# A change to a kernel

A Trainium2 kernel in raw Bass. Each change is traced through the code before it is run; then its result is given, and at the end why.

## The inputs

From the reference program:

~~~python
kernel_name = 'mk_cond_resid_d2_seqx_r2_08221c'
_drawn_inputs = setup_inputs
def setup_inputs(seed: int=0):
    np.random.seed(seed)
    _w = jnp.asarray
    def _rec_inputs():
        import jax
        import jax.numpy as jnp
        _rk = jax.random.key(seed)
        x = -0.0003929 + 0.9999 * jax.random.normal(jax.random.fold_in(_rk, 1), (4, 1024, 1024), jnp.float32)
        _lenS = 1024 - jax.random.randint(jax.random.fold_in(_rk, 7), (4,), 0, max(1, 1024 // 4) + 1, jnp.int32)
        _lenS2 = 1024 - jax.random.randint(jax.random.fold_in(_rk, 8), (4,), 0, max(1, 1024 // 4) + 1, jnp.int32)
        cond_2048 = 0.00782532 + 1.00527 * jax.random.normal(jax.random.fold_in(_rk, 11), (4, 1024), jnp.float32)
        return (x, cond_2048)
    x, cond_2048 = _rec_inputs()
    def _L0_cond_setup():
        import jax, jax.numpy as jnp
        import numpy as np
        HEADS = 16
        EPS = 1e-06
        def _rms_norm(x, g):
            xf = x.astype(jnp.float32)
            y = xf * jax.lax.rsqrt(jnp.mean(xf * xf, axis=-1, keepdims=True) + EPS)
            return y.astype(x.dtype) * g
        key = jax.random.key(seed)
        ks = jax.random.split(key, 6)
        b, n, dim, emb_dim = (4, 1024, 1024, 1024)
        d_head = dim // HEADS
        return {'x': jax.random.normal(ks[0], (b, n, dim), jnp.float32), 'emb': jax.random.normal(ks[1], (b, 1, emb_dim), jnp.float32), 'W_emb': jax.random.normal(ks[2], (emb_dim, 2 * dim), jnp.float32) * emb_dim ** (-0.5), 'b_emb': jnp.zeros((2 * dim,), jnp.float32), 'g_norm': jnp.ones((dim,), jnp.float32), 'W_qkv': jax.random.normal(ks[3], (dim, 3 * dim), jnp.float32) * dim ** (-0.5), 'g_q': jnp.ones((d_head,), jnp.float32), 'g_k': jnp.ones((d_head,), jnp.float32), 'W_out': jax.random.normal(ks[4], (dim, dim), jnp.float32) * dim ** (-0.5)}
    _L0_cond_all = _L0_cond_setup()
    _L0_cond_in = {k: v for k, v in _L0_cond_all.items() if k in ('W_emb', 'b_emb', 'g_norm', 'W_qkv', 'g_q', 'g_k', 'W_out')}
    del _L0_cond_all
    def _L1_cond_setup():
        import jax, jax.numpy as jnp
        import numpy as np
        key = jax.random.key(seed)
        k1, k2, k3 = jax.random.split(key, 3)
        B, L, D, K = (4, 2048, 1024, 4)
        x = jax.random.normal(k1, (B, L, D), dtype=jnp.float32)
        w = jax.random.normal(k2, (K, 1, D), dtype=jnp.float32) * 0.1
        b = jax.random.normal(k3, (D,), dtype=jnp.float32) * 0.1
        return {'x': x, 'w': w, 'b': b}
    _L1_cond_all = _L1_cond_setup()
    _L1_cond_in = {k: v for k, v in _L1_cond_all.items() if k in ('b',)}
    del _L1_cond_all
    return {'x': x, 'cond_2048': cond_2048, 'L0_cond_W_emb': _L0_cond_in['W_emb'], 'L0_cond_b_emb': _L0_cond_in['b_emb'], 'L0_cond_g_norm': _L0_cond_in['g_norm'], 'L0_cond_W_qkv': _L0_cond_in['W_qkv'], 'L0_cond_g_q': _L0_cond_in['g_q'], 'L0_cond_g_k': _L0_cond_in['g_k'], 'L0_cond_W_out': _L0_cond_in['W_out'], 'L1_cond_b': _L1_cond_in['b']}
def setup_inputs(seed=0):
    import zlib
    import numpy as np
    out = dict(_drawn_inputs(seed))
    spreads = {'L0_cond_b_emb': (0.0, 0.1),
     'L0_cond_g_norm': (1.0, 0.578),
     'L0_cond_g_q': (1.0, 0.6),
     'L0_cond_g_k': (1.0, 0.6)}
    factors = {}
    for name, (base, spread) in spreads.items():
        noise = np.random.default_rng([zlib.crc32(name.encode()), seed]).standard_normal(out[name].shape)
        drawn = base * np.exp(spread * noise) if base else spread * noise
        out[name] = jnp.asarray(drawn.astype(out[name].dtype))
    for name, factor in factors.items():
        out[name] = (out[name] * factor).astype(out[name].dtype)
    return out
~~~

## The kernel

This version passes the check below. Parts that the changes do not touch are left out, as marked.

~~~python
from contextlib import ExitStack
import numpy as np
import concourse.bass as bass
from concourse import mybir
P = 128
F32 = mybir.dt.float32
F16 = mybir.dt.float16
U32 = mybir.dt.uint32
I32 = mybir.dt.int32
ALU = mybir.AluOpType
ACT = mybir.ActivationFunctionType
AX = mybir.AxisListType
RMAX = bass.bass_isa.ReduceOp.max
EPS = 1e-6
DH = 64
# ... lines 16 to 18 left out
QKV_DOWN = 2.0 ** -16
# ... lines 20 to 23 left out
def need(eng, sem, count):
    if isinstance(count, int) and count <= 0:
        return
    eng.wait_ge(sem, count)
def dims(x, W_qkv):
    B, N, D = x.shape
    K = D // P
    assert N == D and K == 8 and B >= 3 and W_qkv.shape == (D, 3 * D)
    return B, N, D, K
def bass_cond_attention_conv(nc, x, cond, W_emb, b_emb, g_norm, W_qkv, g_q, g_k, W_out, b_conv, out):
    B, N, D, K = dims(x, W_qkv)
    U = B * K
    with ExitStack() as ctx:
        def sb(name, shape, dt):
            return ctx.enter_context(nc.sbuf_tensor(name, shape, dt))
        const = dict(
            eye32=sb("eye32", [P, P], F32), eye16=sb("eye16", [P, P], F16),
# ... lines 41 to 45 left out
            carry=sb("carry", [P, U], F32),
            g_qk=sb("g_qk", [P, DH], F32),
            l_scale=sb("l_scale", [P, 1], F32),
            taps=sb("taps", [P, B, K], F32), conv_b=sb("conv_b", [P, K], F32),
# ... lines 50 to 53 left out
        o_dram = nc.dram_tensor("o_dram", [B * (K // 2) * K, P, 4 * P], F16, kind="Internal").ap()
# ... lines 55 to 57 left out
def prepare(nc, const, w_dram, mod_dram, x, cond, W_emb, b_emb, g_norm, W_qkv, g_q, g_k, W_out, b_conv):
    B, N, D, K = dims(x, W_qkv)
    NE = 2 * D // 512
    rows = B * K + 4 * K
    row_embb, row_g, row_cb = B * K, B * K + 2 * K, B * K + 3 * K
    with ExitStack() as ctx:
# ... lines 64 to 67 left out
        def sem(name):
            return ctx.enter_context(nc.semaphore(name))
# ... lines 70 to 169 left out
            nc.gpsimd.tensor_copy(const["eye16"][:], const["eye32"][:]).then_inc(eyed, 1)
# ... lines 171 to 175 left out
        def _(act):
            act.wait_ge(wo_scaled, 1)
            for c in range(K):
                nc.scalar.activation(const["wo"][:, c, 0, :], wo_raw[:, c, :], ACT.Copy,
                                     scale=wo_top[:, 3:4]).then_inc(wo_hi, 1)
            for c in range(K):
# ... lines 182 to 184 left out
                for j in range(3):
                    nc.scalar.activation(by_head(c, 0, j), raw_by_head(c, j), ACT.Copy,
                                         scale=wq_inv[:, c:c + 1]).then_inc(wq_hi, 1)
# ... lines 188 to 193 left out
            nc.tensor.transpose(ps_s[:, 0:rows], small[:], const["eye32"][0:rows, 0:rows]).then_inc(small_t, 1)
# ... lines 195 to 211 left out
        def _(v):
# ... lines 213 to 221 left out
            nc.vector.tensor_copy(smallT[:], ps_s[:, 0:rows]).then_inc(small_c, 1)
# ... lines 223 to 308 left out
            step(nc.vector.tensor_copy(const["taps"][:], smallT[:, 0:B * K].rearrange("p (b c) -> p b c", c=K)))
            step(nc.vector.tensor_scalar(const["taps"][:, B - 1, :], const["taps"][:, B - 1, :], 1.0, None, ALU.add))
            step(nc.vector.tensor_copy(const["conv_b"][:], smallT[:, row_cb:rows]))
def main(nc, const, w_dram, mod_dram, xn_dram, o_dram, x, W_qkv, out):
    B, N, D, K = dims(x, W_qkv)
    U = B * K
    NS = 2 * K
    HN = N // 2
    KH = K // 2
    NG = K // 2
    QG = 2 * P
    TAPS = B
    H = TAPS - 1
    INV_UP = 2.0 ** 22
    x_t = x.rearrange("b n d -> (b n) d")
    out_t = out.rearrange("b n d -> (b n) d")
    with ExitStack() as ctx:
# ... lines 326 to 329 left out
        def sem(name):
            return ctx.enter_context(nc.semaphore(name))
        w_sb = sb("w_sb", [P, K, 2, 6 * DH], F16)
        xn_sb = sb("xn_sb", [P, K, 2 * K, P], F16)
        stage = sb("stage", [P, 2, 2 * KH, 3 * DH], F32)
        x_in = sb("x_in", [P, D], F32)
# ... lines 336 to 345 left out
        oT = sb("oT", [P, QG], F32)
        oT_pair = sb("oT_pair", [P, 2, QG], F16)
        oT_in = sb("oT_in", [P, K, 2, QG], F16)
        xr = sb("xr", [P, 2, HN], F32)
        eye_x = sb("eye_x", [P, P], F32)
        one = sb("one", [P, 1], F32)
        y_now = sb("y_now", [P, 2], F32)
        yT = sb("yT", [P, 4, H + QG], F32)
        ends = sb("ends", [P, K, H], F32)
        acc = sb("acc", [P, 4, QG], F32)
        pair = sb("pair", [P, 2, D], F16)
        pairT = sb("pairT", [P, 2 * K, P], F16)
        rows = sb("rows", [P, 2, D], F32)
# ... lines 359 to 364 left out
        scores = psum("scores", [P, 2, N], F32)
        values = psum("values", [P, 512], F32)
        proj = psum("proj", [P, 2, 512], F32)
        misc = psum("misc", [P, 512], F32)
        gate = sem("gate")
        w_in = [sem(f"w_in{i}") for i in range(4)]
        xn_in = [sem(f"xn_in{i}") for i in range(K)]
# ... lines 372 to 378 left out
        x_mod = sem("x_mod")
        x_hi = sem("x_hi")
        x_lo = sem("x_lo")
        xT_in = sem("xT_in")
        x_st = sem("x_st")
        qkv_mm = sem("qkv_mm")
        qkv_ev = sem("qkv_ev")
        h_sq = sem("h_sq")
        h_ss = sem("h_ss")
# ... lines 388 to 391 left out
        h_lo = sem("h_lo")
        v_hi = sem("v_hi")
        v_lo = sem("v_lo")
        h_tr = sem("h_tr")
        h_ev = sem("h_ev")
# ... lines 397 to 400 left out
        exp_done = sem("exp_done")
# ... lines 402 to 413 left out
        o_hi = sem("o_hi")
        o_low = sem("o_low")
        o_st = sem("o_st")
# ... lines 417 to 423 stand in the diff
        op_mm = sem("op_mm")
        y_ev = sem("y_ev")
        halo = sem("halo")
        cv = sem("cv")
# ... lines 428 to 433 stand in the diff
            ((1, 3, 4), (2, 0, 4), (3, 0, 1)),
            ((3, 1, 4), (4, 0, 4)),
            ((5, 0, 4), (6, 0, 2)),
# ... lines 437 to 439 left out
        def in_units(unit, eng, load_rows=None):
            for u in range(U):
                if load_rows and u % K == 0 and u // K + 1 < B:
                    load_rows(u // K + 1)
# ... lines 444 to 457 stand in the diff
            return isinstance(u, int)
        @block.sync
        def _(sp):
# ... lines 461 to 467 left out
            def load_x(v):
                need(sp, x_lo, v)
                passed()
                sp.wait_ge(h_ss, 2 * (v - K) + 2)
                passed()
                sp.dma_start(x_in[:], x_t[bass.ds(v * P, P), :]).then_inc(x_ld, 16)
            def transpose_x(v, pair_, xT_, done):
                sp.wait_ge(x_lo, v + 1)
                passed()
                sp.dma_start_transpose(xT_, pair_.rearrange("p a n -> p (a n)")).then_inc(done, 16)
            def store_xn(v):
# ... lines 479 to 482 left out
                sp.dma_start(xn_dram[bass.ds(v - K, 1)].rearrange("a p n -> (a p) n"),
                             pairT[:].rearrange("p c n -> p (c n)")).then_inc(x_st, 16)
            def keep_xn(v):
                sp.wait_ge(xn_in[K - 1], 16 * (v // K + 1))
                sp.wait_ge(xT_in, 16 * (v - K))
                sp.sem_inc(xT_in, 16)
                sp.wait_ge(x_st, 16 * (v - K))
                sp.sem_inc(x_st, 16)
# ... lines 491 to 497 left out
            def load_xn(b, t):
                sp.wait_ge(qkv_mm, K * (b * K - 1) + t + 1)
                sp.wait_ge(x_st, 16 * ((b - 1) * K + t + 1))
                sp.dma_start(xn_sb[:, t].rearrange("p c n -> p (c n)"), xn_dram[(b - 1) * K + t]
                             ).then_inc(xn_in[t], 16)
# ... lines 503 to 509 left out
            def store_o(u, g):
                sp.wait_ge(o_low, NG * u + g + 1)
                passed()
                sp.dma_start(o_dram[bass.ds((u // K) * (NG * K) + g * K + u % K, 1)].rearrange("a p n -> (a p) n"),
                             oT_pair[:].rearrange("p s n -> p (s n)")).then_inc(o_st, 16)
            def load_oT(T):
                need(sp, op_mm, 2 * T)
                passed()
                sp.wait_ge(o_st, 16 * (NG * (T + K - 1) + 2))
                passed()
                sp.dma_start(oT_in[:].rearrange("p c s n -> p c (s n)"),
                             o_dram[bass.ds(T * (K // 2), K)].rearrange("c p n -> p c n")).then_inc(oT_ld, 16)
            def x_block(T, par):
                return x_t[bass.ds((T - par) * P, QG), par * HN:(par + 1) * HN].rearrange("(a p) n -> p a n", p=P)
            def load_xr(T, par):
                need(sp, op_mm, 2 * T)
                passed()
                sp.dma_start(xr[:], x_block(T, par)).then_inc(xr_ld, 16)
            def store_out(T, par, hh):
                sp.wait_ge(f_ev, 2 * T + hh + 1)
# ... lines 530 to 548 stand in the diff
                batch_ends = static(u) and u // K + 1 < B
                direct = batch_ends and u % K == K - 1
# ... lines 551 to 565 stand in the diff
                    if p == 1:
                        if begun:
                            store_o(u - 1, 2)
                        if outs and not last:
                            load_xr(T, par)
                    if p == 2:
                        if xs and direct:
                            transpose_x(v, pair, xn_sb[:, K - 1], xn_in[K - 1])
                        elif xs:
                            if begun:
                                sp.wait_ge(x_st, 16 * u)
                                passed()
                            transpose_x(v, pair, pairT[:], xT_in)
                    if p == 3:
                        if fins:
                            store_out(T - 1, 1 - par, 0)
                        if begun:
                            store_o(u - 1, 3)
                        if xs and direct:
                            keep_xn(v)
                        elif xs:
# ... lines 587 to 598 stand in the diff
                    if p == 6:
                        if xs and not (static(u) and v + 1 >= U):
                            load_x(v + 1)
                        if more:
                            load_w(w + 1, 2)
# ... lines 604 to 610 stand in the diff
            for v in range(K):
                sp.dma_start(first_x[v], x_t[v * P:(v + 1) * P, :]).then_inc(first_x_ld[v], 16)
                if v == 0:
# ... lines 614 to 616 left out
            for v in range(K):
                transpose_x(v, first_pair[v % 4], xn_sb[:, v], xn_in[v])
            for i in range(4):
                load_w(1, i)
            load_x(K)
# ... lines 622 to 645 stand in the diff
                need(pe, exp_done, slot(u, 2 * p))
                if p == 0:
                    pe.wait_ge(h_ev, 3 * u + 2)
                    pe.wait_ge(k_ev, u + 1)
                if p == KH:
                    pe.wait_ge(h_ev, 3 * u + 3)
# ... lines 652 to 661 left out
            def attend(u, g, par, part):
                n = NG * u + g
                if part == 0:
                    pe.wait_ge(inv_ev, n + 1)
                    if g == 0:
                        pe.wait_ge(v_lo, 2 * u + 2)
                    for i in range(4):
                        pe.wait_ge(pT_in[4 * (g % 2) + i], 16 * (2 * u + g // 2 + 1))
                for c in range(part * KH, (part + 1) * KH):
                    for i, j in ((0, 0), (1, 0), (0, 1)):
                        for h in range(2):
                            first = 4 * (g % 2) + h
# ... lines 674 to 690 left out
            def project(w, t, q0, q1, fins=None):
                if q0 == 0:
# ... lines 693 to 695 left out
                    if fins is not None and t < 2:
                        pe.wait_ge(y_ev, 2 * fins + t + 1)
                    if static(w) and w % K == 0:
                        pe.wait_ge(xn_in[t], 16 * (w // K + 1))
# ... lines 700 to 705 left out
                if q1 == 4:
                    last.then_inc(qkv_mm, 1)
            def stacks(w, hf, j, bank, free):
                pe.wait_ge(h_hi, 2 * w + hf + 1)
                pe.wait_ge(h_lo, 2 * w + hf + 1)
                need(pe, *free)
                f16_bank = bank.bitcast(F16).rearrange("p (a n) -> p a n", a=2)
                for a in range(2):
                    for t in range(KH):
# ... lines 715 to 749 stand in the diff
                last = u + 1 == U
                for p in range(K):
# ... lines 752 to 754 left out
                    elif p % 2 == 0 and begun:
# ... lines 756 to 766 left out
                    if outs and p >= 5 and not last:
                        free0 = ((oT_ld, 8 * (T - par) + 16), (xr_ld, 16 * (T + 1)), (eye_done, T - par + 2),
                                 (qkv_ev, K * w + 7) if qkv else (y_ev, 2 * T - 1))
                        free1 = ((h_ev, 3 * w + 2) if qkv else (y_ev, 2 * T),)
                        if p == 5:
                            out_product(T, par, 0, 0, oT_in, xr, free0)
# ... lines 773 to 788 stand in the diff
                    if fins and p == 1:
                        out_transposes(T - 1, 0, (k_ev, u + 1))
                    if fins and p == 4:
                        out_transposes(T - 1, 1, (f_ev, 2 * T - 1))
# ... lines 793 to 801 left out
            stacks(0, 0, 0, misc[:], (qkv_ev, 0))
            stacks(0, 0, 1, proj[:, 1, :], (qkv_ev, K))
            stacks(0, 1, 1, misc[:], (h_ev, 1))
# ... lines 805 to 825 stand in the diff
                s = 2 * p + h
                act.wait_ge(bias_done, slot(u, s) + 1)
                need(act, lo_done, slot(u, s) - 1)
                if s % 4 == 0:
                    need(act, inv_done, NG * u + s // 4 - 7)
                nc.scalar.activation(prob[:, h, :], scores[:, h, :], ACT.Exp, bias=bias[:, s:s + 1],
                                     scale=const["l_scale"][:, 0:1],
                                     accum_out=total[:, par * NS + s:par * NS + s + 1]).then_inc(exp_done, 1)
            def high(u, p, h):
                s = 2 * p + h
                act.wait_ge(exp_done, slot(u, s) + 1)
                need(act, pT_in[(s + 4) % 8], 16 * (2 * u + (s + 4) // 8))
                nc.scalar.activation(p_pair[:, s % 4, 0, :], prob[:, h, :], ACT.Copy).then_inc(hi_done, 1)
            def read_projection(w, t):
                hf = t // KH
                act.wait_ge(qkv_mm, K * w + t + 1)
# ... lines 842 to 844 left out
                nc.scalar.activation(stage[:, hf, 2 * (t % KH):2 * (t % KH) + 2, :],
                                     proj[:, t % 2, 0:6 * DH].rearrange("p (h n) -> p h n", h=2), ACT.Copy,
                                     scale=QKV_DOWN).then_inc(qkv_ev, 1)
            def squares(w, hf, free):
# ... lines 849 to 851 left out
                nc.scalar.activation(square[:].rearrange("p (t n) -> p t n", n=2 * DH),
                                     stage[:, hf, :, 0:2 * DH], ACT.Square).then_inc(h_sq, 1)
# ... lines 854 to 861 left out
            def high_values(w, par, hf):
                act.wait_ge(qkv_ev, K * w + (hf + 1) * KH)
                need(act, pv_done, NG * (w - 1))
                nc.scalar.activation(v_pair[:, par, 2 * KH * hf:2 * KH * (hf + 1), 0:DH],
                                     stage[:, hf, :, 2 * DH:3 * DH], ACT.Copy).then_inc(v_hi, 1)
            def read_stacks(w, par, hf, j, count, bank, done=h_ev):
                act.wait_ge(h_tr, 4 * w + count + 1)
                nc.scalar.activation(stack[:, par, 2 * j:2 * j + 2, hf * HN:(hf + 1) * HN],
                                     bank.bitcast(F16).rearrange("p (a n) -> p a n", a=2),
                                     ACT.Copy).then_inc(done, 1)
            def x_square(v, i, ring, buffer, loaded, dump, free):
                act.wait_ge(*loaded)
# ... lines 874 to 877 left out
            def x_high(v, buffer, pair_, free):
                act.wait_ge(x_mod, v + 1)
                need(act, *free)
                nc.scalar.activation(pair_[:, 0], buffer, ACT.Copy).then_inc(x_hi, 1)
            def inverse_rows(u, g):
                n = NG * u + g
                act.wait_ge(inv_tr, n + 1)
                need(act, all_mm, n)
                nc.scalar.activation(inv_row[:], inv_bank, ACT.Copy).then_inc(inv_ev, 1)
            def read_inverses(u, g):
                n = NG * u + g
                act.wait_ge(all_mm, n + 1)
                need(act, o_done, n)
                nc.scalar.activation(inv_all[:], values[:, QG:2 * QG], ACT.Copy,
                                     scale=1.0 / INV_UP).then_inc(all_ev, 1)
# ... lines 893 to 900 stand in the diff
                nc.scalar.activation(eye_x[:], const["eye32"][:], ACT.Copy,
                                     scale=y_now[:, 1:2]).then_inc(eye_done, 2)
# ... lines 903 to 915 stand in the diff
                last = u + 1 == U
                for p in range(K):
                    if last and p == 2:
# ... lines 919 to 927 stand in the diff
                        inverse_rows(u - 1, 3)
                    if p == 0:
                        if fins:
                            read_y(T - 1, T + par, 1)
# ... lines 932 to 1010 left out
            squares(0, 1, (h_ss, 1))
            read_stacks(0, 0, 0, 0, 0, misc[:])
            read_stacks(0, 0, 0, 1, 1, proj[:, 1, :])
            high_halves(0, 1)
            read_stacks(0, 0, 1, 1, 2, misc[:], k_ev)
# ... lines 1016 to 1037 stand in the diff
        def _(pool):
            def half_power(w, hf):
                pool.wait_ge(h_ms, 2 * w + hf + 1)
                need(pool, h_n, 2 * (2 * w + hf))
                nc.gpsimd.tensor_tensor(rs[:], ms[:], const["power"][:, 0:4 * KH], ALU.pow).then_inc(h_pw, 1)
            def half_low(w, hf):
# ... lines 1044 to 1049 left out
                last.then_inc(h_lo, 1)
            def low_values(w, par, hf):
                pool.wait_ge(v_hi, 2 * w + hf + 1)
                vp = v_pair[:, par, 2 * KH * hf:2 * KH * (hf + 1), :]
                nc.gpsimd.tensor_tensor(vp[:, :, DH:2 * DH], stage[:, hf, :, 2 * DH:3 * DH], vp[:, :, 0:DH],
                                        ALU.subtract).then_inc(v_lo, 1)
# ... lines 1056 to 1059 left out
                                        ALU.pow).then_inc(x_pw, 1)
            def x_low(v, buffer, pair_):
                pool.wait_ge(x_hi, v + 1)
# ... lines 1063 to 1069 stand in the diff
                for p in range(K):
                    if p == 0 and xs:
                        x_power(v, par, 2)
# ... lines 1073 to 1104 left out
        def _(dve):
# ... lines 1106 to 1114 left out
            def low(u, p, h):
                s = 2 * p + h
                dve.wait_ge(hi_done, slot(u, s) + 1)
                nc.vector.tensor_tensor(p_pair[:, s % 4, 1, :], prob[:, h, :], p_pair[:, s % 4, 0, :],
                                        ALU.subtract).then_inc(lo_done, 1)
            def read_keys(w, par):
                dve.wait_ge(h_tr, 4 * w + 3)
                nc.vector.tensor_copy(stack[:, par, 2:4, HN:2 * HN],
                                      misc[:].bitcast(F16).rearrange("p (a n) -> p a n", a=2)).then_inc(k_ev, 1)
            def sums(w, hf):
                n = 2 * w + hf
                dve.wait_ge(h_sq, n + 1)
                nc.vector.tensor_reduce(ms[:], square[:].rearrange("p (t d) -> p t d", d=DH), axis=AX.X,
                                        op=ALU.add).then_inc(h_ss, 1)
                dve.wait_ge(h_ss, n + 1)
# ... lines 1130 to 1151 left out
            def x_shift(v, buffer):
                dve.wait_ge(x_mul, v + 1)
                nc.vector.tensor_tensor(buffer, buffer, rows[:, 1], ALU.add).then_inc(x_mod, 1)
            def invert(u, g, par):
                n = NG * u + g
                dve.wait_ge(exp_done, slot(u, 4 * g) + 4)
# ... lines 1158 to 1164 left out
                nc.vector.scalar_tensor_tensor(out=inv_pair[:, g % 2, :, 2:4], in0=one_, scalar=INV_UP,
                                               in1=inv_pair[:, g % 2, :, 0:2], op0=ALU.mult,
                                               op1=ALU.subtract).then_inc(inv_done, 1)
            def scale_values(u, g):
# ... lines 1169 to 1172 left out
                nc.vector.tensor_tensor(oT[:], values[:, 0:QG], inv_all[:], ALU.mult).then_inc(o_done, 1)
            def set_scale(T):
                need(dve, y_ev, 2 * T)
                need(dve, eye_done, T)
                for i, name in enumerate(("y_scale", "back")):
                    nc.vector.tensor_scalar(y_now[:, i:i + 1], one[:], const[name][:, bass.ds(T, 1)], None,
                                            ALU.mult).then_inc(y_set, 1)
            def convolve(T, par, hh, i):
# ... lines 1181 to 1202 stand in the diff
                begun = not (static(u) and u == 0)
                last = u + 1 == U
                for p in range(K):
# ... lines 1206 to 1224 left out
                    if p == 3 and fins:
                        convolve(T - 1, 1 - par, 1, 1)
                    if p == 4 and qkv:
                        normalise(w, 0)
                    if p == 5 and qkv:
# ... lines 1230 to 1237 stand in the diff
                        convolve(T, par, 0, 0)
                    elif p == 7 and qkv:
                        read_keys(w, 1 - par)
# ... lines 1241 to 1260 left out
            for hf in range(2):
                sums(0, hf)
                normalise(0, hf)
# ... lines 1264 to 1274 stand in the diff
def kernel(**inputs):
    import numpy as _np
    import concourse.bacc as _bacc
# ... lines 1278 to 1289 left out
~~~

## The check

Each version is built for the chip and then run in the instruction-level simulator with its race detector on. The run must end, and the outputs must be finite and agree with the reference within bounds. A version can fail by a data race, a semaphore race, a deadlock, NaN or inf, wrong values, a read of memory that it has not written, or a refusal by the build. The simulator fills memory that was never written with NaN and refuses most reads of bytes that still belong to an earlier tile.

## Change 1, to the kernel above

~~~diff
--- before.py
+++ after.py
@@ -417,7 +417,9 @@
         oT_ld = sem("oT_ld")
         last_oT_ld = [sem(f"last_oT_ld{i}") for i in range(NG)]
         xr_ld = sem("xr_ld")
-        last_xr_ld = [sem(f"last_xr_ld{i}") for i in range(3)]
+        last_xr_ld = [sem(f"last_xr_ld{i}") for i in range(K + 1)]
+        op_first = sem("op_first")
+        y_first = sem("y_first")
         one_done = sem("one_done")
         y_set = sem("y_set")
         eye_done = sem("eye_done")
@@ -428,6 +430,7 @@
         f_tr = sem("f_tr")
         f_ev = sem("f_ev")
         f_st = [sem(f"f_st{i}") for i in range(2)]
+        odd_st = [sem(f"odd_st{i}") for i in range(2)]
         block = ctx.enter_context(nc.Block())
         quarters = (
             ((0, 0, 4), (1, 0, 3)),
@@ -444,14 +447,36 @@
                 unit(u, u % 2, qkv=u + 1 < U, xs=u + K < U, outs=u >= K, fins=u > K)
         last_oT = [xn_sb[:, 2 * i:2 * i + 2].rearrange("p a c n -> p (a c n)").rearrange(
             "p (c s n) -> p c s n", c=K, s=2) for i in range(NG)]
-        last_xr = [w_sb[:].rearrange("p c s n -> p (c s n)").bitcast(F32)[:, i * D:(i + 1) * D].rearrange(
-            "p (a n) -> p a n", a=2) for i in range(3)]
+        w_f32 = w_sb[:].rearrange("p c s n -> p (c s n)").bitcast(F32)
+        last_xr = [x_.rearrange("p (a n) -> p a n", a=2) for x_ in (
+            pairT[:].rearrange("p c n -> p (c n)").bitcast(F32),
+            rows[:, 0], rows[:, 1], pair[:].rearrange("p a n -> p (a n)").bitcast(F32), x_in[:],
+            w_f32[:, 0:D], w_f32[:, D:2 * D], w_f32[:, 2 * D:3 * D],
+            xr[:].rearrange("p a n -> p (a n)"))]
+        stage_f32 = stage[:].rearrange("p a t n -> p (a t n)")
+        last_yT = stage_f32[:, 0:4 * (H + QG)].rearrange("p (m n) -> p m n", m=4)
+        last_acc = stage_f32[:, 4 * (H + QG):4 * (H + 2 * QG)].rearrange("p (m n) -> p m n", m=4)
         first_x = [pT[:, i].rearrange("p c n -> p (c n)").bitcast(F32) for i in range(K)]
         first_pair = [p_pair[:, i] for i in range(4)]
         square = x_in
+        last_y = scores[:, 0, 0:QG]
         inv_bank = values[0:4, QG:QG + P].bitcast(F16)
-        def fin(hh):
-            return acc[:, 2 * hh:2 * hh + 2, :].rearrange("p m n -> p (m n)")
+        def odd_tail(T):
+            return static(T) and T >= U - K - 1 and T % 2 == 1
+        def yT_of(T):
+            return last_yT if odd_tail(T) else yT[:]
+        def acc_of(T):
+            return last_acc if odd_tail(T) else acc[:]
+        def fin(T, hh):
+            return acc_of(T)[:, 2 * hh:2 * hh + 2, :].rearrange("p m n -> p (m n)")
+        def stored(T, hh):
+            if odd_tail(T):
+                return odd_st[hh], 8 * (T - (U - K - 1)) + 16
+            if static(T) and T >= U - K:
+                return f_st[hh], 16 * (U - K - 1) + 8 * (T - (U - K)) + 16
+            return f_st[hh], 16 * (T + 1)
+        def o_half(u, g, i):
+            return last_oT[g][:, K - 1, i] if u == U - 1 else oT_pair[:, i]
         def slot(u, s):
             return NS * u + s
         def static(u):
@@ -530,19 +555,29 @@
                 passed()
                 cols = (4 * par + 2 * hh) * P
                 sp.dma_start(out_t[bass.ds((T - par) * P, QG), cols:cols + QG].rearrange("(a p) n -> p a n", p=P),
-                             fin(hh).rearrange("p (a n) -> p a n", a=2)).then_inc(f_st[hh], 16)
+                             fin(T, hh).rearrange("p (a n) -> p a n", a=2)).then_inc(stored(T, hh)[0], 16)
             def load_last_oT(g):
-                sp.wait_ge(o_st, 16 * (NG * (U - 1) + g + 1))
+                sp.wait_ge(o_st, 16 * (NG * (U - 2) + g + 1))
                 sp.wait_ge(qkv_mm, K * U)
-                sp.dma_start(last_oT[g].rearrange("p c s n -> p c (s n)"),
-                             o_dram[((B - 1) * NG + g) * K:((B - 1) * NG + g + 1) * K].rearrange("c p n -> p c n")
-                             ).then_inc(last_oT_ld[g], 16)
+                first = ((B - 1) * NG + g) * K
+                sp.dma_start(last_oT[g][:, 0:K - 1].rearrange("p c s n -> p c (s n)"),
+                             o_dram[first:first + K - 1].rearrange("c p n -> p c n")).then_inc(last_oT_ld[g], 16)
             def load_last_xr(i):
-                T = U - K + i
-                sp.wait_ge(qkv_mm, K * U)
-                if i >= 3:
-                    sp.wait_ge(op_mm, 2 * (T - 2))
-                sp.dma_start(last_xr[i % 3], x_block(T, i % 2)).then_inc(last_xr_ld[i % 3], 16)
+                T = U - K - 1 + i
+                if i == 0:
+                    sp.wait_ge(x_st, 16 * (U - K))
+                elif i < 3:
+                    sp.wait_ge(x_mod, U)
+                elif i == 3:
+                    sp.wait_ge(xn_in[K - 1], 16 * B)
+                elif i == 4:
+                    sp.wait_ge(h_ss, 2 * U)
+                    sp.wait_ge(x_lo, U)
+                elif i < 8:
+                    sp.wait_ge(qkv_mm, K * U)
+                else:
+                    sp.wait_ge(op_mm, 2 * (U - K - 1))
+                sp.dma_start(last_xr[i], x_block(T, T % 2)).then_inc(last_xr_ld[i], 16)
             def unit(u, par, qkv, xs, outs, fins):
                 w, v, T = u + 1, u + K, u - K
                 more = qkv and not (static(u) and u + 2 >= U)
@@ -551,15 +586,15 @@
                 begun = not (static(u) and u == 0)
                 last = u + 1 == U
                 for p in range(K):
-                    if last and p == 0:
-                        load_xr(T, par)
                     for h in range(2):
                         if p:
                             transpose_p(u, 2 * p - 2 + h)
                         elif begun:
                             transpose_p(u - 1, NS - 2 + h)
-                    if last and p == 0:
-                        for i in range(3):
+                    if u + 2 == U and p == 7:
+                        load_last_xr(0)
+                    if last:
+                        for i in ((1,), (), (2,), (), (3,), (4,), (5,), (6,))[p]:
                             load_last_xr(i)
                     if p == 0 and outs and par == 0:
                         load_oT(T)
@@ -587,12 +622,11 @@
                             store_xn(v)
                     if p == 6 and fins:
                         store_out(T - 1, 1 - par, 1)
-                    if last and p == 6:
-                        load_last_oT(0)
-                    if last and p == 7:
-                        store_out(T, par, 0)
+                    if last and p in (1, 3, 5):
+                        load_last_oT(p // 2)
+                    if p == 5 and not last:
+                        store_o(u, 0)
                     if p == 5:
-                        store_o(u, 0)
                         if more:
                             load_w(w + 1, 0)
                             load_w(w + 1, 1)
@@ -604,7 +638,8 @@
                     if p == 7:
                         if more:
                             load_w(w + 1, 3)
-                        store_o(u, 1)
+                        if not last:
+                            store_o(u, 1)
                     if batch_ends and u % K == K - 2:
                         for t in ((), (), (0, 1), (2, 3), (4,), (5, 6), (), ())[p]:
                             load_xn(u // K + 1, t)
@@ -622,24 +657,15 @@
             in_units(unit, sp, load_rows)
             for h in range(2):
                 transpose_p(U - 1, NS - 2 + h)
-            load_last_oT(1)
-            load_last_xr(3)
-            store_out(U - K - 1, 1, 1)
-            store_o(U - 1, 2)
-            load_last_oT(2)
-            store_out(U - K, 0, 0)
-            load_last_xr(4)
-            store_out(U - K, 0, 1)
-            store_o(U - 1, 3)
             load_last_oT(3)
-            for i in range(1, K):
-                T = U - K + i
-                if 5 <= i + 4 < K:
-                    load_last_xr(i + 4)
+            for i in range(7, K + 1):
+                load_last_xr(i)
+            for T in range(U - K - 1, U):
                 for hh in range(2):
-                    store_out(T, i % 2, hh)
+                    store_out(T, T % 2, hh)
             for hh in range(2):
-                sp.wait_ge(f_st[hh], 16 * U)
+                sp.wait_ge(*stored(U - 1, hh))
+                sp.wait_ge(*stored(U - 2, hh))
         @block.tensor
         def _(pe):
             def score(u, p, par):
@@ -715,35 +741,49 @@
                         last = nc.tensor.transpose(f16_bank[:, a, t * P:(t + 1) * P], qk_pair[:, j, a, t, :],
                                                    const["eye16"][:])
                 last.then_inc(h_tr, 1)
-            def out_product(T, par, hh, i, oT_, xr_, free):
+            def out_product(T, par, hh, i, oT_, xr_, free, c0=0, c1=K):
                 m = 4 * par + 2 * hh + i
-                if i == 0:
-                    for wait in free:
-                        need(pe, *wait)
-                dst = proj[:, hh, i * QG:(i + 1) * QG]
-                for c in range(K):
+                for wait in free:
+                    need(pe, *wait)
+                dst = last_y if T == U - 1 and hh == i == 1 else proj[:, hh, i * QG:(i + 1) * QG]
+                if T == U - 1:
+                    pe.wait_ge(exp_done, NS * U)
+                for c in range(c0, c1):
                     for a, b in ((0, 0), (0, 1), (1, 0)):
                         nc.tensor.matmul(dst, const["wo"][:, c, b, m * P:(m + 1) * P], oT_[:, c, a, :],
-                                         start=(c == 0 and a == b == 0), stop=False)
+                                         start=(c == 0 and a == b == 0 and c1 == K), stop=False)
+                if c1 < K:
+                    return
                 for a in range(2):
                     last = nc.tensor.matmul(dst[:, a * P:(a + 1) * P], xr_[:, a, (2 * hh + i) * P:(2 * hh + i + 1) * P],
-                                            eye_x[:], start=False, stop=(a == 1))
+                                            eye_x[:], start=False, stop=(a == 1 and (c0 == 0 or i == 1)))
                 if i == 1:
                     last.then_inc(op_mm, 1)
+                elif T == U - 1 and hh == 1:
+                    last.then_inc(op_first, 1)
             def out_transposes(T, hh, free):
                 pe.wait_ge(cv, 16 * T + 8 * (hh + 1))
                 need(pe, *free)
                 for a in range(2):
                     for i in range(2):
                         last = nc.tensor.transpose(misc[:, (2 * a + i) * P:(2 * a + i + 1) * P],
-                                                   acc[:, 2 * hh + i, a * P:(a + 1) * P], const["eye32"][:])
+                                                   acc_of(T)[:, 2 * hh + i, a * P:(a + 1) * P], const["eye32"][:])
                 last.then_inc(f_tr, 1)
-            def tail_product(i, hh):
-                T = U - K + i
-                loaded = ((last_oT_ld[i // 2], 16), (last_xr_ld[i % 3], 16 * (i // 3 + 1)), (eye_done, U - K + 2))
+            def tail_transposes(T, hh):
+                out_transposes(T, hh, (f_ev, 2 * T + hh))
+            def tail_begin(hh, i):
+                T, par = U - K, 0
+                if i == 0:
+                    need(pe, y_ev, 2 * T + hh - 1)
+                    nc.tensor.matmul(proj[:, hh, :], const["eye16"][0:4, 0:P],
+                                     const["eye16"][0:4, 8:9].to_broadcast([4, 2 * QG]), start=True, stop=False)
+                out_product(T, par, hh, i, last_oT[0], None, ((last_oT_ld[0], 16),), 0, K - 1)
+            def tail_product(i, hh, c0=0):
+                T, g = U - K + i, i // 2
+                free = ((last_oT_ld[g], 16), (o_low, NG * (U - 1) + g + 1), (last_xr_ld[i + 1], 16),
+                        (eye_done, U - K + 2), (y_ev, 2 * T + hh - 1))
                 for m in range(2):
-                    out_product(T, i % 2, hh, m, last_oT[i // 2], last_xr[i % 3],
-                                loaded + ((y_ev, 2 * T + hh - 1),))
+                    out_product(T, i % 2, hh, m, last_oT[g], last_xr[i + 1], free if m == 0 else (), c0)
             def unit(u, par, qkv, xs, outs, fins):
                 w, T = u + 1, u - K
                 begun = not (static(u) and u == 0)
@@ -773,16 +813,13 @@
                             out_product(T, par, 0, 1, oT_in, xr, ())
                         else:
                             out_product(T, par, 1, p - 6, oT_in, xr, free1)
-                    if last and p in (1, 3):
-                        loaded = ((oT_ld, 8 * (T - par) + 16), (xr_ld, 16 * (T + 1)), (eye_done, T - par + 2))
+                    if last and p < 4:
                         hh = p // 2
-                        free = (h_ev, 3 * U) if hh == 0 else (y_ev, 2 * T)
-                        for i in range(2):
-                            out_product(T, par, hh, i, oT_in, xr, loaded + (free,))
-                    if last and p == 6:
-                        out_transposes(T, 0, (f_ev, 2 * T))
-                    if last and p >= 6:
-                        tail_product(0, p - 6)
+                        out_product(T, par, hh, p % 2, oT_in, last_xr[0],
+                                    ((oT_ld, 8 * (T - par) + 16), (last_xr_ld[0], 16), (eye_done, T - par + 2),
+                                     (y_ev, 2 * T) if hh else (h_ev, 3 * U)))
+                    elif last:
+                        tail_begin((p - 4) // 2, p % 2)
                     if qkv and outs and p == 5:
                         stacks(w, 0, 0, misc[:], (f_ev, 2 * T if fins else 0))
                         stacks(w, 0, 1, proj[:, 1, :], (qkv_ev, K * w + 8))
@@ -805,21 +842,25 @@
             stacks(0, 1, 0, proj[:, 0, :], (qkv_ev, K - 1))
             in_units(unit, pe)
             attend(U - 1, 2, 1, 1)
-            out_transposes(U - K - 1, 1, (f_ev, 2 * (U - K) - 1))
+            for hh in range(2):
+                tail_product(0, hh, K - 1)
             tail_product(1, 0)
             inverses(U - 1, 3)
+            tail_transposes(U - K - 1, 0)
             tail_product(1, 1)
-            out_transposes(U - K, 0, (f_ev, 2 * (U - K)))
+            tail_transposes(U - K - 1, 1)
             attend(U - 1, 3, 1, 0)
+            tail_transposes(U - K, 0)
             attend(U - 1, 3, 1, 1)
-            out_transposes(U - K, 1, (f_ev, 2 * (U - K) + 1))
             for i in range(2, K):
                 T = U - K + i
-                for hh in range(2):
-                    tail_product(i, hh)
-                    out_transposes(T - 1, hh, (f_ev, 2 * T - 2 + hh))
+                tail_product(i, 0)
+                tail_transposes(T - 2, 1)
+                tail_product(i, 1)
+                tail_transposes(T - 1, 0)
+            tail_transposes(U - 2, 1)
             for hh in range(2):
-                out_transposes(U - 1, hh, (f_ev, 2 * U - 2 + hh))
+                tail_transposes(U - 1, hh)
         @block.scalar
         def _(act):
             def exponent(u, p, h, par):
@@ -893,8 +934,11 @@
             def o_high(u, g):
                 n = NG * u + g
                 act.wait_ge(o_done, n + 1)
-                need(act, o_st, 16 * n)
-                nc.scalar.activation(oT_pair[:, 0], oT[:], ACT.Copy).then_inc(o_hi, 1)
+                if u == U - 1:
+                    act.wait_ge(qkv_mm, K * U)
+                else:
+                    need(act, o_st, 16 * n)
+                nc.scalar.activation(o_half(u, g, 0), oT[:], ACT.Copy).then_inc(o_hi, 1)
             def scaled_eye(T):
                 act.wait_ge(y_set, T + 2)
                 need(act, op_mm, 2 * T)
@@ -903,13 +947,23 @@
             def read_y(T, scales, hh):
                 act.wait_ge(y_set, scales)
                 act.wait_ge(op_mm, 2 * T + hh + 1)
-                need(act, cv, 16 * (T - 1) + 8 * (hh + 1))
-                nc.scalar.activation(yT[:, 2 * hh:2 * hh + 2, H:H + QG],
+                if T == U - K - 1:
+                    act.wait_ge(h_lo, 2 * U)
+                    act.wait_ge(v_lo, 2 * U)
+                else:
+                    need(act, cv, 16 * (T - (2 if static(T) and T >= U - K else 1)) + 8 * (hh + 1))
+                nc.scalar.activation(yT_of(T)[:, 2 * hh:2 * hh + 2, H:H + QG],
                                      proj[:, hh, :].rearrange("p (m n) -> p m n", m=2), ACT.Copy,
                                      scale=y_now[:, 0:1]).then_inc(y_ev, 1)
+            def read_last_y(i):
+                T = U - 1
+                act.wait_ge(*((op_first, 1), (op_mm, 2 * U))[i])
+                act.wait_ge(cv, 16 * (T - 1))
+                nc.scalar.activation(yT_of(T)[:, 2 + i, H:H + QG], (proj[:, 1, 0:QG], last_y)[i], ACT.Copy,
+                                     scale=y_now[:, 0:1]).then_inc((y_first, y_ev)[i], 1)
             def read_out(T, hh):
                 act.wait_ge(f_tr, 2 * T + hh + 1)
-                nc.scalar.activation(fin(hh), misc[:], ACT.Copy).then_inc(f_ev, 1)
+                nc.scalar.activation(fin(T, hh), misc[:], ACT.Copy).then_inc(f_ev, 1)
             def unit(u, par, qkv, xs, outs, fins):
                 w, v, T = u + 1, u + K, u - K
                 begun = not (static(u) and u == 0)
@@ -919,9 +973,6 @@
                         read_y(T, T - par + 2, 0)
                     if last and p == 4:
                         read_y(T, T - par + 2, 1)
-                    if last and p == 7:
-                        read_out(T, 0)
-                        read_y(U - K, U - K + 2, 0)
                     if p % 2 == 1 and p >= 3:
                         inverse_rows(u, (p - 3) // 2)
                     elif p == 1 and begun:
@@ -1016,22 +1067,29 @@
             read_stacks(0, 0, 1, 0, 3, proj[:, 0, :])
             high_values(0, 0, 1)
             in_units(unit, act)
+            scales = U - K + 2
             read_inverses(U - 1, 2)
-            read_y(U - K, U - K + 2, 1)
+            read_y(U - K, scales, 0)
+            read_y(U - K, scales, 1)
             o_high(U - 1, 2)
+            read_y(U - K + 1, scales, 0)
+            inverse_rows(U - 1, 3)
+            read_out(U - K - 1, 0)
+            read_y(U - K + 1, scales, 1)
             read_out(U - K - 1, 1)
-            read_y(U - K + 1, U - K + 2, 0)
-            inverse_rows(U - 1, 3)
-            read_y(U - K + 1, U - K + 2, 1)
             read_out(U - K, 0)
             read_inverses(U - 1, 3)
-            read_out(U - K, 1)
             o_high(U - 1, 3)
-            for i in range(2, K):
-                T = U - K + i
-                for hh in range(2):
-                    read_y(T, U - K + 2, hh)
-                    read_out(T - 1, hh)
+            for T in range(U - K + 2, U):
+                read_y(T, scales, 0)
+                read_out(T - 2, 1)
+                if T + 1 < U:
+                    read_y(T, scales, 1)
+                else:
+                    read_last_y(0)
+                    read_last_y(1)
+                read_out(T - 1, 0)
+            read_out(U - 2, 1)
             for hh in range(2):
                 read_out(U - 1, hh)
         @block.gpsimd
@@ -1063,7 +1121,7 @@
                 nc.gpsimd.tensor_tensor(pair_[:, 1], buffer, pair_[:, 0], ALU.subtract).then_inc(x_lo, 1)
             def o_lower(u, g):
                 pool.wait_ge(o_hi, NG * u + g + 1)
-                nc.gpsimd.tensor_tensor(oT_pair[:, 1], oT[:], oT_pair[:, 0], ALU.subtract).then_inc(o_low, 1)
+                nc.gpsimd.tensor_tensor(o_half(u, g, 1), oT[:], o_half(u, g, 0), ALU.subtract).then_inc(o_low, 1)
             def unit(u, par, qkv, xs, outs, fins):
                 w, v = u + 1, u + K
                 begun = not (static(u) and u == 0)
@@ -1181,22 +1239,27 @@
                 n = 4 * T + 2 * hh + i
                 m = 2 * hh + i
                 c = 4 * par + m
-                dve.wait_ge(y_ev, 2 * T + hh + 1)
-                need(dve, f_st[hh], 16 * T)
+                y_, acc_ = yT_of(T), acc_of(T)
+                if T == U - 1 and m == 2:
+                    dve.wait_ge(y_first, 1)
+                else:
+                    dve.wait_ge(y_ev, 2 * T + hh + 1)
+                if T != U - K - 1:
+                    need(dve, *stored(T - (2 if static(T) and T >= U - K else 1), hh))
                 need(dve, halo, 2 * n)
-                nc.vector.tensor_scalar(yT[:, m, 0:H], ends[:, c, :], const["carry"][:, bass.ds(T, 1)], None,
+                nc.vector.tensor_scalar(y_[:, m, 0:H], ends[:, c, :], const["carry"][:, bass.ds(T, 1)], None,
                                         ALU.mult).then_inc(halo, 1)
                 for k in range(TAPS - 1, -1, -1):
                     if k == TAPS - 1:
-                        nc.vector.tensor_scalar(acc[:, m, :], yT[:, m, k:k + QG], const["taps"][:, k, c:c + 1],
+                        nc.vector.tensor_scalar(acc_[:, m, :], y_[:, m, k:k + QG], const["taps"][:, k, c:c + 1],
                                                 const["conv_b"][:, c:c + 1], ALU.mult, ALU.add).then_inc(cv, 1)
                         dve.wait_ge(halo, 2 * n + 1)
-                        nc.vector.tensor_copy(ends[:, c, :], yT[:, m, QG:QG + H]).then_inc(halo, 1)
+                        nc.vector.tensor_copy(ends[:, c, :], y_[:, m, QG:QG + H]).then_inc(halo, 1)
                         dve.wait_ge(halo, 2 * n + 2)
                     else:
                         dve.wait_ge(cv, 4 * n + TAPS - 1 - k)
-                        nc.vector.scalar_tensor_tensor(out=acc[:, m, :], in0=yT[:, m, k:k + QG],
-                                                       scalar=const["taps"][:, k, c:c + 1], in1=acc[:, m, :],
+                        nc.vector.scalar_tensor_tensor(out=acc_[:, m, :], in0=y_[:, m, k:k + QG],
+                                                       scalar=const["taps"][:, k, c:c + 1], in1=acc_[:, m, :],
                                                        op0=ALU.mult, op1=ALU.add).then_inc(cv, 1)
             def unit(u, par, qkv, xs, outs, fins):
                 w, v, T = u + 1, u + K, u - K
@@ -1230,8 +1293,6 @@
                         sums(w, 1)
                     if p == 6 and qkv and not outs:
                         normalise(w, 1)
-                    if last and p >= 4:
-                        convolve(T, par, p // 2 - 2, p % 2)
                     if last and p == 5:
                         set_scale(U - K)
                     if p == 7 and outs and not last:
@@ -1264,11 +1325,11 @@
             in_units(unit, dve)
             invert(U - 1, 3, 1)
             scale_values(U - 1, 2)
-            for T in range(U - K, U):
+            for T in range(U - K - 1, U):
                 for hh in range(2):
                     for i in range(2):
                         convolve(T, T % 2, hh, i)
-                if T == U - K + 1:
+                if T == U - K:
                     scale_values(U - 1, 3)
 _INS = ["x", "cond_2048", "L0_cond_W_emb", "L0_cond_b_emb", "L0_cond_g_norm", "L0_cond_W_qkv",
         "L0_cond_g_q", "L0_cond_g_k", "L0_cond_W_out", "L1_cond_b"]
~~~

### Trace

1. Hunks, with K=8, B=4, U=32, NG=4, QG=256, H=3, D=1024.
- Semaphores: `last_xr_ld` grows to 9; `op_first`, `y_first`, `odd_st[0..1]` are added.
- Aliases: `last_xr[0..8]` lie over `pairT`, `rows[:,0]`, `rows[:,1]`, `pair`, `x_in`, three pieces of `w_sb`, `xr`. `last_yT` and `last_acc` lie over `stage`, `last_y` over `scores[:,0,0:QG]`. Helpers `odd_tail`, `stored`, `o_half`.
- SP: `store_out` uses `stored`; `load_last_oT` loads K-1 chunks; new waits in `load_last_xr`; the last unit drops `store_o` and `load_xr`; new tail.
- PE: `out_product` gains `c0`, `c1` and an `exp_done` wait; `tail_begin` adds a zeroing matmul on `proj[:,hh,:]`; tail reordered.
- ACT: `o_high` writes `last_oT` for u=31; new `read_y` waits; `read_last_y`; tail reordered.
- Pool: `o_lower` uses `o_half`.
- DVE: `convolve` uses the new buffers; the tail starts at T=23.

2. Shapes. `stage` holds 2·8·192 = 3072 f32; `last_yT` takes 0:1036, `last_acc` 1036:2060, so it fits. Each `last_xr` source is 1024 f32, and `w_sb` holds 8·2·384 f16 = 3072 f32, exactly three pieces. `last_oT[g][:,7,i]` is 256 f16, like `oT_pair[:, i]`. No buffer is added.

3. `stored`. Odd T=23,25,..,31 gives `odd_st` 16,32,..,80. `f_st` stands at 16·23 = 368 after T=0..22; T=24 gives 368+0+16 = 384, T=30 gives 432. Can two stores be in flight on one semaphore? The store of T+2 follows `convolve(T+2)`, which waits `stored(T)` in full; `convolve(24)` waits `stored(22)` = 368. The final waits, 80 and 432, are the totals.

4. `load_last_oT(g)` waits `o_st >= 16*(120+g+1)`. Stores of unit 30 are numbers 121 to 124; g=2 and g=3 are issued in unit 31 at p=1 and p=3. The loads come at p=1,3,5 for g=0,1,2 and in the tail for g=3, needing 121, 122, 123, 124 stores: each is reachable, and 124 is the total. `o_high(30,3)` still waits `o_st >= 16*123`. Chunk 7 is written by `o_high(31,g)` after `qkv_mm >= K*U` (last PE read of `xn_sb`), disjoint from DMA chunks 0..6. `tail_product` waits `o_low >= 125+g`, which implies `o_hi`; `tail_begin` reads chunks 0..6 only, behind `last_oT_ld[0]`.

5. `load_last_xr`, each against the last user of its bytes.
- i=0, `pairT`: `x_st >= 16*24`. v=8..31 give 24 increments of 16; the last, `keep_xn(31)`, first waits 16·23, so every `store_xn` has finished.
- i=1,2, `rows`: `x_mod >= 32`, the last `x_shift`, which follows `x_mul`. The rest of `load_rows` is left out.
- i=3, `pair`: `xn_in[7] >= 64`, the fourth increment, from the direct transpose of v=31; earlier transposes are covered by `x_st` on SP.
- i=4, `x_in` (`square`): `h_ss >= 64` is `sums(31,1)`, the last read.
- i=5..7, `w_sb`: `qkv_mm >= 256`.
- i=8, `xr`: `op_mm >= 46`, both products of T=22, the last user, since T=23 now reads `last_xr[0]`.
Each semaphore gets one DMA; T = 23+i matches `last_xr[i+1]` for T = 24+i in `tail_product`.

6. `stage` reuse. `read_y(23)` waits `h_lo >= 64` and `v_lo >= 64`; ACT's `high_values` precedes `v_lo`. The bodies of `normalise` and `half_low` are left out. `convolve(23)` writes `last_yT` and `last_acc` only after `y_ev >= 47`, hence behind those waits. Later reuse: `read_y(T)` waits `cv >= 16(T-2)+8(hh+1)`, all reads by `convolve(T-2,hh)`; for T=24 that is T=22, the last user of `yT`. `read_last_y` waits `cv >= 480`, covering T=29.

7. `tail_begin` accumulation. `eye16[0:4, 8:9]` is zero, so the matmul writes zeros over all 512 columns and 128 partitions of bank `proj[:,hh]` with `start=True`. The Trainium skill's "PSUM — Partial Sum Buffer" states that a start clears the bank's written-bits and a matmul sets them on the columns it writes. With `c1 = 7` no later matmul starts; in `tail_product(0,hh,7)` `c == 0` never holds. So both halves add onto zero. `stop` comes only at i=1 there. Does another start hit those banks in between? `qkv` is false in unit 31; `attend` and `inverses` write `values`, `out_transposes` writes `misc`. The zero-step moving operand: the Trainium skill does not say whether the build accepts it; this stays open. Bank free: hh=0 waits `y_ev >= 47` (read of T=23, hh 0), hh=1 waits 48.

8. `eye_x` for T=23: `out_product` runs at p=0..3 behind `eye_done >= 24`; `scaled_eye(24)` waits `op_mm >= 48`, reached at p=3. Its call site is left out. Waits moved out of `if i == 0` only repeat or add.

9. `last_y`. T=31, hh=1, i=1 writes `scores` bank 0 after `exp_done >= 512`, the final count. DVE's reads of the scores precede `bias_done`, which `exponent` waits on. `read_last_y(0)` reads `proj[:,1,0:256]` after `op_first`, while PE writes the `scores` bank, a different one. `read_last_y(1)` waits `op_mm >= 64`. `convolve(31)` m=2 waits `y_first`, m=3 waits `y_ev >= 64`, the 64th increment.

10. Deadlock, tail by hand. ACT `read_y(23,0/1)` at p=2,4 need `op_mm` 47, 48 (PE p=1,3) and feed `tail_begin` at p=4,6. `last_oT_ld[0]` is issued at SP p=1. PE `tail_product(0,hh,7)` needs `o_low >= 125`, made inside the unit. ACT: `read_inverses(31,2)`, then `read_y(24,0/1)` (`op_mm` 49, 50), `o_high(31,2)` after DVE `scale_values(31,2)`. PE `tail_product(1,0)` needs `y_ev` 49; `tail_transposes(23,0)` needs `cv` 376, from `convolve(23,0)`. `tail_product(1,1)` needs `y_ev` 50. `attend(31,3,1,0)` needs `inverse_rows(31,3)`, already past. `tail_transposes(24,0)` needs `cv` 392 and `f_ev` 48; ACT `read_out(24,0)` precedes `read_inverses(31,3)`, whose `all_mm` 128 comes from `inverses` or `attend(31,3,..)`, none blocked by it. DVE `scale_values(31,3)` follows `convolve(24)`, ahead of `convolve(25)`; it needs those ACT steps, PE's `attend(31,3,1,1)` and Pool's `o_lower(31,2)`. `convolve(25)` needs the stores of 23, issued by SP after loads whose waits are met.

11. Loop T=26: PE `tail_product(2,0)` needs `y_ev` 51 and `o_low` 126; ACT `read_y(26,0)` needs `cv` 392; `tail_transposes(24,1)` needs `f_ev` 49. `tail_transposes(25,0)` needs `cv` 408, `f_ev` 50. `tail_product(4,·)` needs `o_low` 127 and `tail_product(6,·)` 128, both raised on Pool behind `o_high` steps earlier on ACT. `f_tr` and `f_ev` run in order (23,0),(23,1),(24,0).. to 64. `read_out(T,hh)` overwrites `acc_of(T)` after `f_tr`, as before; `misc` is guarded by `f_ev >= 2T+hh`. No cycle appears.

12. Weighing. Counts, alias waits and order close on printed lines. The riskiest new access is the split accumulation of T=24 in `proj`, closed by the zeroing `start=True` matmul and `c1 == K` in the start condition; next the DMA into `pairT`, closed by `x_st >= 16*(U-K)`. The open risks are a build refusal of the broadcast operand and readers in left-out lines. The forecast is a pass.

Verdict before the run: it passes the check (chance of passing: 66 in 100).

### Result

The version passed the check. It also gave the right result on a Trainium2 chip.

## Why change 1 passed

A near version failed with a data race:

~~~text
PsumBankConflict: PSUM bank conflict (core 0): Activation READ(proj) and the earlier PE WRITE(proj) both use PSUM bank 6, partitions 0-31, and nothing orders them: the earlier instruction is PE instruction #20383 and engine Activation is only synchronized with PE instructions through #20362.
Prior Instruction I-27531 :  PE Matmult out=[dt.float32@proj_set+768:[[1024, 128], [1, 256]]] in=[dt.float16@xn_sb_set+15616:[[16384, 128], [1, 256]], dt.float16@wo_set+13184:[[16384, 128], [1, 128]]] start_tensor_calc=False stop_tensor_calc=False tile_size=(128, 128) tile_position=(0, 0) 
[cut]
~~~

From that version to this one:

~~~diff
--- before.py
+++ after.py
@@ -460,4 +460,5 @@
         first_pair = [p_pair[:, i] for i in range(4)]
         square = x_in
+        last_y = scores[:, 0, 0:QG]
         inv_bank = values[0:4, QG:QG + P].bitcast(F16)
         def odd_tail(T):
@@ -745,5 +746,7 @@
                 for wait in free:
                     need(pe, *wait)
-                dst = proj[:, hh, i * QG:(i + 1) * QG]
+                dst = last_y if T == U - 1 and hh == i == 1 else proj[:, hh, i * QG:(i + 1) * QG]
+                if T == U - 1:
+                    pe.wait_ge(exp_done, NS * U)
                 for c in range(c0, c1):
                     for a, b in ((0, 0), (0, 1), (1, 0)):
@@ -957,5 +960,5 @@
                 act.wait_ge(*((op_first, 1), (op_mm, 2 * U))[i])
                 act.wait_ge(cv, 16 * (T - 1))
-                nc.scalar.activation(yT_of(T)[:, 2 + i, H:H + QG], proj[:, 1, i * QG:(i + 1) * QG], ACT.Copy,
+                nc.scalar.activation(yT_of(T)[:, 2 + i, H:H + QG], (proj[:, 1, 0:QG], last_y)[i], ACT.Copy,
                                      scale=y_now[:, 0:1]).then_inc((y_first, y_ev)[i], 1)
             def read_out(T, hh):
~~~

The tightest new place is the last output tile, T = 31, hh = 1. For PE's matmuls of this tile, `read_last_y(0)` waits only on `op_first >= 1`, raised by the last matmul of the i = 0 half, so ACT reads `proj[:, 1, 0:QG]` while PE goes on with the i = 1 half. `proj[:, 1, :]` is 512 fp32, one bank.

In the near version `dst = proj[:, hh, i * QG:(i + 1) * QG]` put that second half in the same bank. The message shows a PE write at `proj_set+768`, which is 512 + 256, so `proj[:, 1, 256:512]`. It is #20383, while ACT is synchronized only through #20362, 21 instructions earlier. With `wo` laid out as K × 2 × D per partition, the operands `wo_set+13184` (c = 6, b = 0, m = 7) and `xn_sb_set+15616` (`last_oT[3]`, c = 6, a = 1) make #20383 the 21st matmul of the i = 1 half of T = 31, so #20362 is the matmul carrying `op_first`.

The rule stands in the message and in the Trainium skill's "PSUM — Partial Sum Buffer": two engines on one bank × quadrant collide even on disjoint columns. `read_y` escapes this because `op_mm` rises only after both halves.

The line that keeps it right is `dst = last_y if T == U - 1 and hh == i == 1`, which moves the second half to `scores[:, 0, 0:QG]`, another tensor. `pe.wait_ge(exp_done, NS * U)`, 512, frees it from the last Exp, and `read_last_y(1)` reads it behind `op_mm >= 64`. The near version on a chip: not run.

The trace in hindsight. Step 9 decided it: it placed PE's second half in the `scores` bank while `read_last_y(0)` reads `proj[:,1,0:256]`. Step 12 ranked the split accumulation of T=24 and the `pairT` load as riskiest and left out this bank split, the place where the near version broke. The result settles step 7's doubt: the build accepts the `to_broadcast` moving operand, and the chip run gave right values with it. Steps 5 (`load_rows`, `x_mul`), 6 (`normalise`, `half_low`), 8 (the `scaled_eye` call site), 9 (`bias_done` after DVE's reads of the scores) and 10 (`o_low` 125, `all_mm` 128) rested partly on left-out lines.

To carry over. When a change adds an early semaphore so that ACT or DVE reads part of a matmul result while PE continues, check which bank PE's following matmuls write: disjoint columns of the same bank and quadrant still conflict, and any bank borrowed instead needs a wait on its last reader.
